# Vector-engine FFN steps folded into helpers, output-evacuation position moved, unused semaphore name dropped

A Trainium2 kernel in raw Bass, reviewed for correctness before it was run.

## The reference

~~~python
import numpy as np
import jax
import jax.numpy as jnp
def _softmax(x, axis=-1):
    return jax.nn.softmax(x, axis=axis)
def _gelu(x):
    return jax.nn.gelu(x, approximate=True)
def _silu(x):
    return jax.nn.silu(x)
def _sigmoid(x):
    return jax.nn.sigmoid(x)
def _layernorm(x, axis=-1, eps=1e-05):
    m = jnp.mean(x, axis=axis, keepdims=True)
    v = jnp.var(x, axis=axis, keepdims=True)
    return (x - m) / jnp.sqrt(v + eps)
def _scatter_add(tgt, idx, src, axis=0):
    return tgt.at[idx].add(src)
def _segment_sum(src, seg, n):
    return jax.ops.segment_sum(src, seg, n)
kernel_name = 'mk_xattn_ffn_d1_seqx_r2_706ed8'
def setup_inputs(seed: int=0):
    np.random.seed(seed)
    _w = jnp.asarray
    def _rec_inputs():
        import jax
        import jax.numpy as jnp
        _rk = jax.random.key(seed)
        x = -0.0002928 + 1 * jax.random.normal(jax.random.fold_in(_rk, 1), (8, 1024, 512), jnp.float32)
        _lenS = 1024 - jax.random.randint(jax.random.fold_in(_rk, 7), (8,), 0, max(1, 1024 // 4) + 1, jnp.int32)
        _lenS2 = 1024 - jax.random.randint(jax.random.fold_in(_rk, 8), (8,), 0, max(1, 1024 // 4) + 1, jnp.int32)
        _ctx_1024P = jax.random.normal(jax.random.fold_in(_rk, 11), (8, 16, 512), jnp.float32)
        _ctx_1024c = jax.random.dirichlet(jax.random.fold_in(_rk, 511), 0.3 * jnp.ones((16,), jnp.float32), (8, 1024))
        _ctx_1024t = jnp.einsum('bsk,bkd->bsd', _ctx_1024c, _ctx_1024P)
        _ctx_1024t = _ctx_1024t * jax.lax.rsqrt(jnp.mean(jnp.square(_ctx_1024t)) + 1e-12) * 0.953939
        ctx_1024 = -1.39393e-06 + 0.999914 * (_ctx_1024t + 0.3 * jax.random.normal(jax.random.fold_in(_rk, 611), (8, 1024, 512), jnp.float32))
        return (x, ctx_1024)
    x, ctx_1024 = _rec_inputs()
    def _L0_xattn_setup():
        import jax, jax.numpy as jnp
        import numpy as np
        B, S, D, NH = (2, 1024, 512, 8)
        DH = D // NH
        EPS = 1e-06
        LN_EPS = 1e-05
        def _mlstm_cell(q, k, v, igate_w, igate_b, fgate_w, fgate_b, ln_scale):
            Slen = q.shape[0]
            ifg = jnp.concatenate([q, k, v], axis=-1)
            ig = (ifg @ igate_w.T + igate_b).T
            fg = (ifg @ fgate_w.T + fgate_b).T
            qh = q.reshape(Slen, NH, DH).transpose(1, 0, 2)
            kh = k.reshape(Slen, NH, DH).transpose(1, 0, 2)
            vh = v.reshape(Slen, NH, DH).transpose(1, 0, 2)
            log_f = jax.nn.log_sigmoid(fg)
            cs = jnp.cumsum(log_f, axis=1)
            fg_mat = cs[:, :, None] - cs[:, None, :]
            mask = jnp.tril(jnp.ones((Slen, Slen), dtype=bool))
            log_fg_mat = jnp.where(mask, fg_mat, -jnp.inf)
            log_D = log_fg_mat + ig[:, None, :]
            max_log_D = jnp.max(log_D, axis=-1, keepdims=True)
            D_mat = jnp.exp(log_D - max_log_D)
            qk = jnp.einsum('hsd,htd->hst', qh, kh) / np.sqrt(DH)
            C = qk * D_mat
            normalizer = jnp.maximum(jnp.abs(C.sum(axis=-1, keepdims=True)), jnp.exp(-max_log_D))
            h = jnp.einsum('hst,htd->hsd', C / (normalizer + EPS), vh)
            h = h.transpose(1, 0, 2).reshape(Slen, D)
            mu = h.mean(axis=-1, keepdims=True)
            var = h.var(axis=-1, keepdims=True)
            return (h - mu) / jnp.sqrt(var + LN_EPS) * ln_scale
        key = jax.random.key(seed)
        ks = jax.random.split(key, 8)
        rnd = lambda k, sh, s=1.0: jax.random.normal(k, sh, dtype=jnp.float32) * s
        return {'q': rnd(ks[0], (B, S, D)), 'k': rnd(ks[1], (B, S, D)), 'v': rnd(ks[2], (B, S, D)), 'igate_w': rnd(ks[3], (NH, 3 * D), 0.02), 'igate_b': jnp.linspace(3.0, 6.0, NH, dtype=jnp.float32), 'fgate_w': rnd(ks[4], (NH, 3 * D), 0.02), 'fgate_b': rnd(ks[5], (NH,), 0.3162278), 'ln_scale': jnp.ones((D,), dtype=jnp.float32)}
    _L0_xattn_all = _L0_xattn_setup()
    _L0_xattn_in = {k: v for k, v in _L0_xattn_all.items() if k in ('igate_w', 'igate_b', 'fgate_w', 'fgate_b', 'ln_scale')}
    del _L0_xattn_all
    def _L0_ffn_setup():
        import jax, jax.numpy as jnp
        import numpy as np
        B, S, H, F, G = (8, 1024, 512, 2048, 128)
        EPS = 1e-05
        def _dequant(q, scales, g):
            K, N = q.shape
            w = (q.astype(jnp.float32) - 128.0).reshape(K // g, g, N) * scales[:, None, :]
            return w.reshape(K, N)
        key = jax.random.key(seed)
        ks = jax.random.split(key, 8)
        x = jax.random.normal(ks[0], (B, S, H), dtype=jnp.float32)
        ln_gamma = jnp.ones((H,), jnp.float32)
        ln_beta = jnp.zeros((H,), jnp.float32)
        fc1_q = jax.random.randint(ks[1], (H, F), 0, 128, dtype=jnp.int32)
        fc2_q = jax.random.randint(ks[2], (F, H), 0, 128, dtype=jnp.int32)
        fc1_scales = jax.random.uniform(ks[3], (H // G, F), jnp.float32) * 0.02 + 0.001
        fc2_scales = jax.random.uniform(ks[4], (F // G, H), jnp.float32) * 0.02 + 0.001
        fc1_bias = jax.random.normal(ks[5], (F,), jnp.float32) * 0.02
        fc2_bias = jax.random.normal(ks[6], (H,), jnp.float32) * 0.02
        return {'x': x, 'ln_gamma': ln_gamma, 'ln_beta': ln_beta, 'fc1_q': fc1_q, 'fc1_scales': fc1_scales, 'fc1_bias': fc1_bias, 'fc2_q': fc2_q, 'fc2_scales': fc2_scales, 'fc2_bias': fc2_bias}
    _L0_ffn_all = _L0_ffn_setup()
    _L0_ffn_in = {k: v for k, v in _L0_ffn_all.items() if k in ('ln_gamma', 'ln_beta', 'fc1_q', 'fc1_scales', 'fc1_bias', 'fc2_q', 'fc2_scales', 'fc2_bias')}
    del _L0_ffn_all
    return {'x': x, 'ctx_1024': ctx_1024, 'L0_xattn_igate_w': _L0_xattn_in['igate_w'], 'L0_xattn_igate_b': _L0_xattn_in['igate_b'], 'L0_xattn_fgate_w': _L0_xattn_in['fgate_w'], 'L0_xattn_fgate_b': _L0_xattn_in['fgate_b'], 'L0_xattn_ln_scale': _L0_xattn_in['ln_scale'], 'L0_ffn_ln_gamma': _L0_ffn_in['ln_gamma'], 'L0_ffn_ln_beta': _L0_ffn_in['ln_beta'], 'L0_ffn_fc1_q': _L0_ffn_in['fc1_q'], 'L0_ffn_fc1_scales': _L0_ffn_in['fc1_scales'], 'L0_ffn_fc1_bias': _L0_ffn_in['fc1_bias'], 'L0_ffn_fc2_q': _L0_ffn_in['fc2_q'], 'L0_ffn_fc2_scales': _L0_ffn_in['fc2_scales'], 'L0_ffn_fc2_bias': _L0_ffn_in['fc2_bias']}
def reference(x, ctx_1024, L0_xattn_igate_w, L0_xattn_igate_b, L0_xattn_fgate_w, L0_xattn_fgate_b, L0_xattn_ln_scale, L0_ffn_ln_gamma, L0_ffn_ln_beta, L0_ffn_fc1_q, L0_ffn_fc1_scales, L0_ffn_fc1_bias, L0_ffn_fc2_q, L0_ffn_fc2_scales, L0_ffn_fc2_bias):
    import jax
    import jax.numpy as jnp
    def _L0_xattn_ref(q, k, v, igate_w, igate_b, fgate_w, fgate_b, ln_scale):
        import jax, jax.numpy as jnp
        import numpy as np
        B, S, D, NH = (2, 1024, 512, 8)
        DH = D // NH
        EPS = 1e-06
        LN_EPS = 1e-05
        def _mlstm_cell(q, k, v, igate_w, igate_b, fgate_w, fgate_b, ln_scale):
            Slen = q.shape[0]
            ifg = jnp.concatenate([q, k, v], axis=-1)
            ig = (ifg @ igate_w.T + igate_b).T
            fg = (ifg @ fgate_w.T + fgate_b).T
            qh = q.reshape(Slen, NH, DH).transpose(1, 0, 2)
            kh = k.reshape(Slen, NH, DH).transpose(1, 0, 2)
            vh = v.reshape(Slen, NH, DH).transpose(1, 0, 2)
            log_f = jax.nn.log_sigmoid(fg)
            cs = jnp.cumsum(log_f, axis=1)
            fg_mat = cs[:, :, None] - cs[:, None, :]
            mask = jnp.tril(jnp.ones((Slen, Slen), dtype=bool))
            log_fg_mat = jnp.where(mask, fg_mat, -jnp.inf)
            log_D = log_fg_mat + ig[:, None, :]
            max_log_D = jnp.max(log_D, axis=-1, keepdims=True)
            D_mat = jnp.exp(log_D - max_log_D)
            qk = jnp.einsum('hsd,htd->hst', qh, kh) / np.sqrt(DH)
            C = qk * D_mat
            normalizer = jnp.maximum(jnp.abs(C.sum(axis=-1, keepdims=True)), jnp.exp(-max_log_D))
            h = jnp.einsum('hst,htd->hsd', C / (normalizer + EPS), vh)
            h = h.transpose(1, 0, 2).reshape(Slen, D)
            mu = h.mean(axis=-1, keepdims=True)
            var = h.var(axis=-1, keepdims=True)
            return (h - mu) / jnp.sqrt(var + LN_EPS) * ln_scale
        return jax.vmap(lambda qq, kk, vv: _mlstm_cell(qq, kk, vv, igate_w, igate_b, fgate_w, fgate_b, ln_scale))(q, k, v)
    def _L0_ffn_ref(x, ln_gamma, ln_beta, fc1_q, fc1_scales, fc1_bias, fc2_q, fc2_scales, fc2_bias):
        import jax, jax.numpy as jnp
        import numpy as np
        B, S, H, F, G = (8, 1024, 512, 2048, 128)
        EPS = 1e-05
        def _dequant(q, scales, g):
            K, N = q.shape
            w = (q.astype(jnp.float32) - 128.0).reshape(K // g, g, N) * scales[:, None, :]
            return w.reshape(K, N)
        residual = x
        mu = jnp.mean(x, axis=-1, keepdims=True)
        var = jnp.mean(jnp.square(x - mu), axis=-1, keepdims=True)
        h = (x - mu) * jax.lax.rsqrt(var + EPS) * ln_gamma + ln_beta
        hf = h.reshape(-1, H)
        w1 = _dequant(fc1_q, fc1_scales, G)
        y = hf @ w1 + fc1_bias
        y = jax.nn.silu(y)
        w2 = _dequant(fc2_q, fc2_scales, G)
        z = y @ w2 + fc2_bias
        return residual + 0.5 * z.reshape(residual.shape)
    x = x + _L0_xattn_ref(_layernorm(x, axis=-1), ctx_1024, ctx_1024, L0_xattn_igate_w, L0_xattn_igate_b, L0_xattn_fgate_w, L0_xattn_fgate_b, L0_xattn_ln_scale)
    x = x + _L0_ffn_ref(_layernorm(x, axis=-1), L0_ffn_ln_gamma, L0_ffn_ln_beta, L0_ffn_fc1_q, L0_ffn_fc1_scales, L0_ffn_fc1_bias, L0_ffn_fc2_q, L0_ffn_fc2_scales, L0_ffn_fc2_bias)
    return x
_drawn_inputs = setup_inputs
def setup_inputs(seed=0):
    import zlib
    import numpy as np
    out = dict(_drawn_inputs(seed))
    spreads = {'L0_xattn_ln_scale': (1.0, 0.2),
     'L0_ffn_ln_gamma': (1.0, 0.2),
     'L0_ffn_ln_beta': (0.0, 0.1)}
    factors = {}
    for name, (base, spread) in spreads.items():
        noise = np.random.default_rng([zlib.crc32(name.encode()), seed]).standard_normal(out[name].shape)
        drawn = base * np.exp(spread * noise) if base else spread * noise
        out[name] = jnp.asarray(drawn.astype(out[name].dtype))
    for name, factor in factors.items():
        out[name] = (out[name] * factor).astype(out[name].dtype)
    return out
~~~

## The kernel before

This version passed the check below.

Parts that the change does not touch are left out, as marked.

~~~python
from contextlib import ExitStack
import concourse.bass as bass
from concourse import mybir
P = 128
ALU = mybir.AluOpType
ACT = mybir.ActivationFunctionType
F32 = mybir.dt.float32
F32R = mybir.dt.float32r
I32 = mybir.dt.int32
LN_EPS = 1e-5
NORM_EPS = 1e-6
NEG = -1e30
ATANH = [0.33333130962, 0.20014333164, 0.13950958323, 0.14223834211]
LAG = 5
def build(nc, x, ctx, igate_w, igate_b, fgate_w, fgate_b, ln_scale, gamma, beta,
          q1, s1, b1, q2, s2, b2, out):
    B, S, D = x.shape
    NH = igate_w.shape[0]
    DH = D // NH
    PR = NH // 2
    KT = D // P
    F = q1.shape[1]
    NJ = F // P
    CB = S // P
    NG = B * CB
    HC = 4
    R = HC * P
    NU = NJ * NG // HC
    UB = NJ * CB // HC
    UPS = NJ // HC
    POS = 4 * UPS
    Z_POS = (9, 10, 11, 13)
    VW = DH + 1
    assert KT == PR and DH * 2 == P and UPS == 4
    xf = x.rearrange("b s d -> (b s) d")
    cf = ctx.rearrange("b s d -> (b s) d")
    of = out.rearrange("b s d -> (b s) d")
    resid = nc.dram_tensor("resid_scratch", [NG * P, D], F32, kind="Internal").ap()
    with ExitStack() as es:
        def sb(name, shape, dt=F32):
            return es.enter_context(nc.sbuf_tensor(name, shape, dt))
        def pb(name):
            return es.enter_context(nc.psum_tensor(name, [P, 512], F32))
        def sem(name):
            return es.enter_context(nc.semaphore(name))
        w1 = sb("w1", [P, KT, F], F32R)
        w2h = sb("w2h", [P, NJ, D], F32R)
        w2l = sb("w2l", [P, NJ, D], F32R)
        hstage = sb("hstage", [P, KT, P])
        hhi = sb("hhi", [P, 2, KT, R], F32R)
        hlo = sb("hlo", [P, 2, KT, R], F32R)
        ybuf = sb("ybuf", [P, 2, R])
        tbuf = sb("tbuf", [P, R])
        vhalf = sb("vhalf", [P, R])
        yhi = sb("yhi", [P, 4, R], F32R)
        ylo = sb("ylo", [P, 4, R], F32R)
        rin = sb("rin", [P, HC, D])
        xin = sb("xin", [P, 2, D])
        vaug = sb("vaug", [P, 2, PR, 2 * VW])
# ... lines 60 to 103 left out
        fac = sb("fac", [P, 4, NH])
        nrm = sb("nrm", [P, 2, NH])
        gwraw = [t[0:2 * NH, :] for t in (tbuf, vhalf, hx)]
        s1raw = ybuf[0:KT * NJ, 0, 0:P]
        bankA, bankB = pb("bankA"), pb("bankB")
        ypsum = [pb("ypsum0"), pb("ypsum1")]
        zpsum = [pb(f"zpsum{m}") for m in range(HC)]
        l_const, l_gw, l_bias, l_s1c = sem("l_const"), sem("l_gw"), sem("l_bias"), sem("l_s1c")
        l_q1, l_q2, l_s2 = [sem("l_q1_0"), sem("l_q1_1")], sem("l_q2"), sem("l_s2")
        l_x = [sem("l_x0"), sem("l_x1")]
        l_ctx = [sem("l_ctx0"), sem("l_ctx1")]
        l_rin = [sem(f"l_rin{m}") for m in range(HC)]
        st_r = sem("st_r")
        rin_left = [sem(f"rin_left{m}") for m in range(HC)]
        c_zero, c_ident, c_gwT, c_ready = sem("c_zero"), sem("c_ident"), sem("c_gwT"), sem("c_ready")
        c_sel, c_gcopy, c_wg, c_dve = sem("c_sel"), sem("c_gcopy"), sem("c_wg"), sem("c_dve")
        w_one, w_raw, w_hi, w_lo = sem("w_one"), sem("w_raw"), sem("w_hi"), sem("w_lo")
        names = ("x_mv x_eps x_rstd qn_ready qT_psum qT_ready kT_psum kT_ready gate_psum gate_ready "
                 "absf e_ready lf_ready cs_psum a_ready lfsum_ready aT_psum at_ready ats_ready "
                 "ahi_ready an_psum an_ready abc_psum argA argB masked d_ready ex_ready fac_ready kg_ready "
                 "inter_psum hint_raw hint_ready score_psum pA pB h_psum sum_ready nrm_a nrm_b nrm_c rec_ready "
                 "h_sum h_evac h_ready upd_psum st_a state_ready h_mv h_eps h_rstd hs_ready x1_ready o_mv o_eps o_rstd r_coef "
                 "r_a r_ready hn_ready hT_psum hT_ready hg_ready").split()
        s = {n: sem(n) for n in names}
        fc1_part, part_act, part_dve, v_ready, pre_ready, y_ready, yhi_ready, ylo_ready, fc2_part = (
            sem(n) for n in ("fc1_part", "part_act", "part_dve", "v_ready", "pre_ready", "y_ready", "yhi_ready",
                             "ylo_ready", "fc2_part"))
        hhi_ready, hlo_ready, z_free = sem("hhi_ready"), sem("hlo_ready"), sem("z_free")
        block = es.enter_context(nc.Block())
        def wait(eng, semaphore, value):
            if not isinstance(value, int) or value > 0:
                eng.wait_ge(semaphore, value)
        def count7(b, c):
            return (CB - 1) * (b + c // CB) + min(c % CB + 1, CB - 1)
        def chunk_in(b, c):
            return not isinstance(b, int) or 0 <= CB * b + c < NG
        def unit_in(b, u):
            return not isinstance(b, int) or 0 <= UB * b + u < NU
        def slots(eng, slot):
            for c in range(CB - 1):
                slot(0, c)
            with eng.Fori(1, B) as b:
                for c in range(-1, CB - 1):
# ... lines 147 to 149 left out
        def rows(eng, b, c):
            row = (CB * b + c) * P
            return bass.ds(row if isinstance(row, int) else eng.snap(row), P)
        def hv(t2d, e, w=DH):
            return t2d.rearrange("p (r e d) -> p r e d", e=2, d=w)[:, :, e, :]
# ... lines 155 to 160 left out
        def _(sp):
# ... lines 162 to 180 left out
            def slot(b, c):
                g = CB * b + c
                for pos in range(POS):
                    due, i = piece_at(b, c, pos, 0)
                    if due:
                        k, cols = w1_pieces[i]
                        wait(sp, w_one, i - 1)
                        sp.dma_start(rin[:, i % 2, :].bitcast(I32), q1[k * P:(k + 1) * P, cols]).then_inc(l_q1[i % 2], 16)
                    due, i = piece_at(b, c, pos, 1)
                    if due:
                        wait(sp, w_raw, i)
                        sp.dma_start(rin[:, 2, :].bitcast(I32), q2[i * P:(i + 1) * P, :]).then_inc(l_q2, 16)
                        sp.dma_start(rin[:, 3, :], s2[i:i + 1, :].broadcast_to([P, D])).then_inc(l_s2, 16)
                    if pos == 6 and chunk_in(b, c + 1) and not (isinstance(b, int) and g == 0):
                        src = rows(sp, b, c + 1)
                        wait(sp, s["cs_psum"], g + 1)
                        sp.dma_start(vaug[:, (c + 1) % 2, :, 1:1 + P],
                                     cf[src, :].rearrange("p (r d) -> p r d", d=P)
                                     ).then_inc(l_ctx[(c + 1) % 2], 16)
                        wait(sp, s["x1_ready"], g)
                        sp.dma_start(xin[:, (c + 1) % 2, :], xf[src, :]).then_inc(l_x[(c + 1) % 2], 16)
                    if pos == 15 and chunk_in(b, c - 1):
# ... lines 203 to 207 left out
                    if pos == 15 and c % HC == 1 and unit_in(b, UPS * (c - LAG) - NJ):
                        n = g // HC - 2 if isinstance(b, int) else 2 * b + c // HC - 2
                        for m in range(HC):
                            dst = rows(sp, b, c + m - LAG - HC)
                            wait(sp, z_free, HC * n + m + 1)
                            sp.dma_start(of[dst, :], rin[:, m, :]).then_inc(rin_left[m], 16)
                if c % HC == 0 and unit_in(b, UPS * (c + 1 - LAG) - NJ):
                    n = g // HC - 2 if isinstance(b, int) else 2 * b + c // HC - 2
                    for m in range(HC):
                        wait(sp, rin_left[m], 16 * (n + 1))
                        sp.dma_start(rin[:, m, :], resid[rows(sp, b, c + m - 2 * HC), :]).then_inc(l_rin[m], 16)
            slots(sp, slot)
            for m in range(HC):
                sp.wait_ge(rin_left[m], 16 * (NG // HC + 1))
        @block.gpsimd
        def _(pool):
# ... lines 224 to 248 left out
            def slot(b, c):
                g = CB * b + c
                for pos in range(POS):
# ... lines 252 to 254 left out
                    if pos % 4 == 3 and unit_in(b, u):
                        wait(pool, part_dve, 2 * (UB * b + u) + 2)
                        pool.tensor_tensor(ybuf[:, u % 2, :], ybuf[:, u % 2, :], vhalf[:, :], ALU.add
                                           ).then_inc(v_ready, 1)
# ... lines 259 to 262 left out
                    if pos == 0 and chunk_in(b, c - 1) and c % CB > 1:
                        st = state[:, :, :, :].rearrange("p r e w -> p r (e w)")
                        pool.tensor_tensor(st, st, fac[:, 2, 0:PR].unsqueeze(2).broadcast_to([P, PR, 2 * VW]), ALU.mult
                                           ).then_inc(s["st_a"], 1)
                    if pos == 2 and chunk_in(b, c - 1):
                        wait(pool, s["rec_ready"], g)
                        wait(pool, s["h_evac"], g)
                        for e in range(2):
                            last = pool.tensor_tensor(
                                hv(hx[:, :], e), hv(hx[:, :], e),
                                nrm[:, 1, e * PR:e * PR + PR].unsqueeze(2).broadcast_to([P, PR, DH]), ALU.mult)
                        last.then_inc(s["h_ready"], 1)
                    if pos % 4 == 2 and unit_in(b, u - 1):
                        wait(pool, yhi_ready, UB * b + u)
                        pool.tensor_tensor(ylo[:, (u - 1) % 4, :], ybuf[:, (u - 1) % 2, :],
                                          yhi[:, (u - 1) % 4, :].bitcast(F32), ALU.subtract).then_inc(ylo_ready, 1)
# ... lines 279 to 283 left out
                    if pos == 13 and chunk_in(b, c):
# ... lines 285 to 298 left out
                        if c % CB != CB - 1:
                            wait(pool, s["upd_psum"], count7(b, c - 1))
                            wait(pool, s["fac_ready"], g + 1)
                            for e in range(2):
# ... lines 303 to 306 left out
                    if pos == 14:
                        if chunk_in(b, c - 1):
                            wait(pool, s["r_a"], g)
                            pool.tensor_tensor(hx[:, :], hx[:, :], b2h[:, :], ALU.add).then_inc(s["r_ready"], 1)
            slots(pool, slot)
        @block.scalar
        def _(act):
# ... lines 314 to 316 left out
            act.activation(wg[:, KT:2 * KT, :].rearrange("p k h -> p (k h)"),
                           bankA[:, KT * 2 * NH:2 * KT * 2 * NH], ACT.Copy).then_inc(c_gcopy, 1)
            act.activation(s1c[:, :], bankB[:, 0:KT * NJ], ACT.Copy).then_inc(c_gcopy, 1)
            def slot(b, c):
                g = CB * b + c
                for pos in range(POS):
                    u = UPS * (c - LAG) + pos // 4
                    j = u % NJ
                    if pos % 4 == 0 and unit_in(b, u):
                        U = UB * b + u
                        wait(act, fc1_part, 4 * U + 1)
                        wait(act, ylo_ready, U - 1)
                        act.activation(ybuf[:, u % 2, :], ypsum[0][:, :], ACT.Identity, bias=b1c[:, j:j + 1],
                                       scale=s1c[:, j:j + 1]).then_inc(part_act, 1)
                    if pos % 4 == 1 and unit_in(b, u - 1):
                        U = UB * b + u - 1
                        wait(act, v_ready, U + 1)
                        wait(act, y_ready, U)
                        act.activation(tbuf[:, :], ybuf[:, (u - 1) % 2, :], ACT.Tanh, scale=0.5).then_inc(pre_ready, 1)
                    if pos % 4 == 2 and unit_in(b, u):
                        U = UB * b + u
                        wait(act, fc1_part, 4 * U + 3)
                        wait(act, v_ready, U)
                        act.activation(vhalf[:, :], ypsum[0][:, :], ACT.Copy,
                                       scale=s1c[:, 2 * NJ + j:2 * NJ + j + 1]).then_inc(part_act, 1)
                    due, i = piece_at(b, c, pos, 3)
                    if due:
# ... lines 344 to 348 left out
                    if due:
                        act.wait_ge(w_raw, i + 1)
                        act.activation(w2h[:, i, :], ybuf[:, i % 2, :], ACT.Copy).then_inc(w_hi, 1)
                    if pos == 0 and chunk_in(b, c):
                        wait(act, s["qT_psum"], g + 1)
# ... lines 354 to 369 left out
                    if pos == 11 and chunk_in(b, c - 1):
                        wait(act, s["r_coef"], g)
                        wait(act, s["hn_ready"], g)
                        act.activation(hx[:, :], hx[:, :], ACT.Identity, bias=omv[:, 7:8], scale=omv[:, 6:7]
                                       ).then_inc(s["r_a"], 1)
                    if pos == 11 and chunk_in(b, c - 1):
# ... lines 376 to 383 left out
                        if k == 0:
                            wait(act, fc1_part, 4 * NJ * (n - 1))
                        act.activation(hhi[:, n_par, :, k * P:(k + 1) * P], hstage[:, :, :], ACT.Copy
                                       ).then_inc(hhi_ready, 1)
# ... lines 388 to 394 left out
                    if pos % 4 == 2 and unit_in(b, u - 1):
                        U = UB * b + u - 1
                        wait(act, fc2_part, 4 * (U - 3))
                        wait(act, y_ready, U + 1)
                        act.activation(yhi[:, (u - 1) % 4, :], ybuf[:, (u - 1) % 2, :], ACT.Copy
                                       ).then_inc(yhi_ready, 1)
# ... lines 401 to 405 left out
        def _(dve):
            def mean_var(src, st, mv, mvs, eps, value, scale=1.0):
# ... lines 408 to 410 left out
                wait(dve, mvs, value)
                dve.tensor_scalar(mv[:, 2:3], mv[:, 1:2], LN_EPS, scale, ALU.add, ALU.mult).then_inc(eps, 1)
            def x_stats(b, c):
                g = CB * b + c
# ... lines 415 to 428 left out
            for e in range(2):
                dve.tensor_copy(gbias[:, :].rearrange("p (g e r) -> p g e r", g=2, e=2)[:, :, e, :],
                                gbraw[:, :].rearrange("p (g r e) -> p g r e", g=2, e=2)[:, :, :, e]).then_inc(c_dve, 1)
            dve.tensor_scalar(b2h[:, :], b2h[:, :], 0.5, None, ALU.mult).then_inc(c_dve, 1)
            dve.wait_ge(c_gcopy, 3)
            dve.tensor_tensor(wg[:, KT:2 * KT, :].rearrange("p k h -> p (k h)"),
                              wg[:, KT:2 * KT, :].rearrange("p k h -> p (k h)"),
                              bankA[:, 2 * KT * 2 * NH:3 * KT * 2 * NH], ALU.add).then_inc(c_wg, 1)
            q_norm(0, 0)
            def log1p(value):
# ... lines 439 to 455 left out
                dve.scalar_tensor_tensor(out=lf[:, :], in0=acc, scalar=-2.0, in1=gtmp[:, 0, :], op0=ALU.mult,
                                         op1=ALU.add).then_inc(s["lf_ready"], 1)
            def h_of_chunk(v):
                banks = [bank[:, 0:PR * VW].rearrange("p (r w) -> p r w", w=VW) for bank in (bankA, bankB)]
# ... lines 460 to 466 left out
                for e in range(2):
                    last = dve.tensor_tensor(hv(hx[:, :], e), banks[e][:, :, 1 - e:1 - e + DH],
                                             hint[:, :, e, 1 - e:1 - e + DH], ALU.add)
                last.then_inc(s["h_evac"], 1)
                wait(dve, s["sum_ready"], v)
                dve.scalar_tensor_tensor(out=nrm[:, 0, :], in0=nrm[:, 1, :], scalar=-1.0, in1=fac[:, 3, :],
                                         op0=ALU.mult, op1=ALU.max).then_inc(s["nrm_a"], 1)
                wait(dve, s["nrm_a"], v)
                dve.tensor_tensor(nrm[:, 0, :], nrm[:, 0, :], nrm[:, 1, :], ALU.max).then_inc(s["nrm_b"], 1)
                wait(dve, s["nrm_b"], v)
                dve.tensor_scalar(nrm[:, 0, :], nrm[:, 0, :], NORM_EPS, None, ALU.add).then_inc(s["nrm_c"], 1)
                wait(dve, s["nrm_c"], v)
                dve.reciprocal(nrm[:, 1, :], nrm[:, 0, :]).then_inc(s["rec_ready"], 1)
            def update_state(b, c):
                later = (c - 1) % CB != 0
                if later:
                    wait(dve, s["st_a"], (CB - 2) * (b + (c - 1) // CB) + (c - 1) % CB)
                wait(dve, s["upd_psum"], count7(b, c - 1))
                for e in range(2):
                    ps = slice(e * DH, e * DH + DH)
                    new = bankB[ps, 0:PR * VW].rearrange("p (r w) -> p r w", w=VW)
                    if later:
                        last = dve.tensor_tensor(state[ps, :, e, :], state[ps, :, e, :], new, ALU.add)
                    else:
                        last = dve.tensor_copy(state[ps, :, e, :], new)
                last.then_inc(s["state_ready"], 1)
            def exponents(b, c):
                g, first = CB * b + c, c % CB == 0
                wait(dve, s["abc_psum"], g + 1)
                for e, (bank, done) in enumerate(((bankA, s["argA"]), (bankB, s["argB"]))):
                    bv = bank[:, :].rearrange("p (r t) -> p r t", t=P)
                    hs = slice(e * PR, e * PR + PR)
                    dve.tensor_copy(mnew[:, c % 2, hs], bv[:, :, P - 1])
                    dve.tensor_tensor(dmat[:, e, :, :], acol[:, hs].unsqueeze(2).broadcast_to([P, PR, P]),
                                      bv, ALU.subtract).then_inc(done, 1)
                mprev = minit[:, :] if first else mnew[:, (c + 1) % 2, :]
                wait(dve, s["argB"], g + 1)
                wait(dve, s["an_ready"], g + 1)
                dve.tensor_tensor(ex[:, 0, :], mprev, an[:, :], ALU.subtract)
                dve.tensor_tensor(ex[:, 1, :], acol[:, :], mnew[:, c % 2, :], ALU.subtract)
                for e in range(2):
                    ps, hs = slice(e * DH, e * DH + DH), slice(e * PR, e * PR + PR)
                    dve.tensor_tensor(ex[ps, 2, 0:PR], mprev[ps, hs], mnew[ps, c % 2, hs], ALU.subtract)
                dve.scalar_tensor_tensor(out=ex[:, 3, :], in0=cs[:, :], scalar=-1.0, in1=an[:, :],
                                         op0=ALU.mult, op1=ALU.subtract).then_inc(s["ex_ready"], 1)
            def slot(b, c):
                g = CB * b + c
                first = c % CB == 0
                for pos in range(POS):
                    u = UPS * (c - LAG) + pos // 4
                    j = u % NJ
                    if pos % 4 == 1 and unit_in(b, u):
                        U = UB * b + u
                        wait(dve, fc1_part, 4 * U + 2)
                        wait(dve, part_act, 2 * U + 1)
                        dve.scalar_tensor_tensor(out=ybuf[:, u % 2, :], in0=ypsum[1][:, :],
                                                 scalar=s1c[:, NJ + j:NJ + j + 1], in1=ybuf[:, u % 2, :],
                                                 op0=ALU.mult, op1=ALU.add).then_inc(part_dve, 1)
                    if pos == 5 and unit_in(b, u - 1):
                        wait(dve, pre_ready, UB * b + u)
                        dve.scalar_tensor_tensor(out=ybuf[:, (u - 1) % 2, :], in0=tbuf[:, :], scalar=1.0,
                                                 in1=ybuf[:, (u - 1) % 2, :], op0=ALU.add, op1=ALU.mult
                                                 ).then_inc(y_ready, 1)
                    if pos in (3, 11, 15) and unit_in(b, u):
                        U = UB * b + u
                        wait(dve, fc1_part, 4 * U + 4)
                        wait(dve, part_act, 2 * U + 2)
                        dve.scalar_tensor_tensor(out=vhalf[:, :], in0=ypsum[1][:, :],
                                                 scalar=s1c[:, 3 * NJ + j:3 * NJ + j + 1], in1=vhalf[:, :],
                                                 op0=ALU.mult, op1=ALU.add).then_inc(part_dve, 1)
                    due, i = piece_at(b, c, pos, 4)
                    if due:
                        wait(dve, l_q2, 16 * (i + 1))
                        wait(dve, l_s2, 16 * (i + 1))
                        wait(dve, w_hi, i - 1)
                        dve.scalar_tensor_tensor(out=ybuf[:, i % 2, :], in0=rin[:, 2, :].bitcast(I32), scalar=-128.0,
                                                 in1=rin[:, 3, :], op0=ALU.add, op1=ALU.mult).then_inc(w_raw, 1)
                    due, i = piece_at(b, c, pos, 6)
                    if due:
                        wait(dve, w_hi, i + 1)
                        dve.tensor_tensor(w2l[:, i, :], ybuf[:, i % 2, :], w2h[:, i, :].bitcast(F32), ALU.subtract
                                          ).then_inc(w_lo, 1)
                        if i == NJ - 1:
                            for m in range(HC):
                                dve.drain().then_inc(rin_left[m], 16)
                    if pos == 0 and chunk_in(b, c):
                        wait(dve, s["kT_psum"], g + 1)
                        dve.tensor_copy(kT[:, :, :].rearrange("p r t -> p (r t)"), bankB[:, :]).then_inc(s["kT_ready"], 1)
                    if pos == 2 and chunk_in(b, c - 1):
                        h_of_chunk(g)
                    if pos == 3 and chunk_in(b, c - 1) and c % CB != 0:
                        update_state(b, c)
                    if pos == 3 and chunk_in(b, c - 1):
                        wait(dve, s["h_ready"], g)
                        mean_var(hx[:, :], hst, hmv, s["h_mv"], s["h_eps"], g)
                    if pos == 3 and chunk_in(b, c):
                        wait(dve, s["gate_psum"], g + 1)
                        dve.tensor_tensor(gate[:, :], bankA[:, 0:2 * NH], gbias[:, :], ALU.add
                                          ).then_inc(s["gate_ready"], 1)
                        wait(dve, s["gate_ready"], g + 1)
                        dve.scalar_tensor_tensor(out=ser[:, 0, :], in0=gate[:, NH:2 * NH], scalar=-1.0,
                                                 in1=gate[:, NH:2 * NH], op0=ALU.mult, op1=ALU.max
                                                 ).then_inc(s["absf"], 1)
                        dve.tensor_scalar(gtmp[:, 0, :], gate[:, NH:2 * NH], 0.0, None, ALU.min)
                    if pos == 4 and chunk_in(b, c - 1):
                        dve.scalar_tensor_tensor(out=hx[:, :], in0=hx[:, :], scalar=hmv[:, 0:1], in1=lnsc[:, :],
                                                 op0=ALU.subtract, op1=ALU.mult).then_inc(s["hs_ready"], 1)
                    if pos == 4 and chunk_in(b, c):
                        log1p(g + 1)
                    if pos == 5 and chunk_in(b, c - 1):
                        wait(dve, s["hs_ready"], g)
                        wait(dve, s["h_rstd"], g)
                        dve.scalar_tensor_tensor(out=hx[:, :], in0=hx[:, :], scalar=hmv[:, 3:4],
                                                 in1=xin[:, (c - 1) % 2, :], op0=ALU.mult, op1=ALU.add
                                                 ).then_inc(s["x1_ready"], 1)
                    if pos == 6 and chunk_in(b, c):
                        wait(dve, s["cs_psum"], g + 1)
                        dve.tensor_copy(cs[:, :], bankA[:, 0:NH])
                        dve.tensor_tensor(acol[:, :], gate[:, 0:NH], bankA[:, 0:NH], ALU.subtract
                                          ).then_inc(s["a_ready"], 1)
                        if first:
                            dve.tensor_copy(lfsum[:, :], lf[:, :]).then_inc(s["lfsum_ready"], 1)
                        else:
                            dve.tensor_tensor(lfsum[:, :], lfsum[:, :], lf[:, :], ALU.add
                                              ).then_inc(s["lfsum_ready"], 1)
                    if pos == 6 and unit_in(b, u):
                        U = UB * b + u
                        wait(dve, fc1_part, 4 * U + 4)
                        wait(dve, part_act, 2 * U + 2)
                        dve.scalar_tensor_tensor(out=vhalf[:, :], in0=ypsum[1][:, :],
                                                 scalar=s1c[:, 3 * NJ + j:3 * NJ + j + 1], in1=vhalf[:, :],
                                                 op0=ALU.mult, op1=ALU.add).then_inc(part_dve, 1)
                    if pos == 6 and chunk_in(b, c - 1):
                        wait(dve, s["x1_ready"], g)
                        dve.bn_stats(ost[:, :], hx[:, :])
                        dve.drain()
                        dve.bn_aggr(omv[:, 0:2], ost[:, :]).then_inc(s["o_mv"], 1)
                        wait(dve, s["o_mv"], g)
                        dve.tensor_scalar(omv[:, 2:3], omv[:, 1:2], LN_EPS, None, ALU.add)
                        dve.tensor_scalar(omv[:, 3:4], omv[:, 1:2], 1.0 + LN_EPS, LN_EPS ** 2, ALU.mult, ALU.add
                                          ).then_inc(s["o_eps"], 1)
                    if pos == 8 and chunk_in(b, c):
                        wait(dve, s["aT_psum"], g + 1)
                        init = NEG if first else at[:, (c + 1) % 2, P - 1:P]
                        dve.tensor_tensor_scan(at[:, c % 2, :], bankB[0:NH, 0:P],
                                               minit[0:NH, 0:1].broadcast_to([NH, P]), init, ALU.max,
                                               ALU.max).then_inc(s["at_ready"], 1)
                        wait(dve, s["at_ready"], g + 1)
                        dve.tensor_copy(ats[0:NH, :], at[:, c % 2, :]).then_inc(s["ahi_ready"], 1)
                        wait(dve, s["ahi_ready"], g + 1)
                        dve.tensor_tensor(ats[32:32 + NH, :], at[:, c % 2, :], ats[0:NH, :].bitcast(F32),
                                          ALU.subtract).then_inc(s["ats_ready"], 1)
                    if pos == 8 and chunk_in(b, c - 1):
                        wait(dve, s["o_rstd"], g)
                        dve.tensor_scalar(omv[:, 6:7], omv[:, 4:5], 1.0, None, ALU.add)
                        dve.tensor_scalar(omv[:, 7:8], omv[:, 0:1], omv[:, 4:5], -1.0, ALU.mult, ALU.mult
                                          ).then_inc(s["r_coef"], 1)
                        wait(dve, s["hT_psum"], g - 1)
                        dve.tensor_scalar(hn[:, :], hx[:, :], omv[:, 0:1], omv[:, 5:6], ALU.subtract, ALU.mult
                                          ).then_inc(s["hn_ready"], 1)
                    if pos == 10 and chunk_in(b, c):
                        wait(dve, s["an_psum"], g + 1)
                        dve.tensor_copy(an[:, :], bankB[:, 0:NH]).then_inc(s["an_ready"], 1)
                    if pos == 10 and chunk_in(b, c + 1):
                        x_stats(b, c + 1)
                    if pos == 12 and chunk_in(b, c):
                        exponents(b, c)
                    if pos == 13 and chunk_in(b, c + 1):
                        q_norm(b, c + 1)
                    if pos in (1, 9, 13) and unit_in(b, u - 1):
                        wait(dve, pre_ready, UB * b + u)
                        dve.scalar_tensor_tensor(out=ybuf[:, (u - 1) % 2, :], in0=tbuf[:, :], scalar=1.0,
                                                 in1=ybuf[:, (u - 1) % 2, :], op0=ALU.add, op1=ALU.mult
                                                 ).then_inc(y_ready, 1)
                    if pos == 13 and chunk_in(b, c - 1):
                        k, n_par = (c - 1) % HC, (c - 1) // HC % 2
                        wait(dve, hhi_ready, g)
                        dve.tensor_tensor(hlo[:, n_par, :, k * P:(k + 1) * P], hstage[:, :, :],
                                          hhi[:, n_par, :, k * P:(k + 1) * P].bitcast(F32), ALU.subtract
                                          ).then_inc(hlo_ready, 1)
                    if pos == 14 and chunk_in(b, c):
                        wait(dve, s["d_ready"], g + 1)
                        wait(dve, s["score_psum"], g + 1)
                        for e, (bank, done) in enumerate(((bankA, s["pA"]), (bankB, s["pB"]))):
                            dv = dmat[:, e, :, :].rearrange("p r t -> p (r t)")
                            dve.tensor_tensor(dv, dv, bank[:, :], ALU.mult).then_inc(done, 1)
                    if pos in Z_POS and c % HC == 1 and unit_in(b, UPS * (c - LAG) - NJ):
                        n = 2 * b + c // HC - 2
                        for m in (Z_POS.index(pos),):
                            wait(dve, l_rin[m], 16 * (n + 1))
                            wait(dve, fc2_part, HC * (NJ * (n + 1) - 1) + m + 1)
                            dve.scalar_tensor_tensor(out=rin[:, m, :], in0=zpsum[m][:, :], scalar=0.25,
                                                     in1=rin[:, m, :], op0=ALU.mult, op1=ALU.add
                                                     ).then_inc(z_free, 1)
            slots(dve, slot)
        @block.tensor
        def _(pe):
            pe.wait_ge(c_ident, 1)
            pe.wait_ge(l_gw, 12 * 16)
            for k in range(3 * KT):
                last = pe.transpose(bankA[:, k * 2 * NH:(k + 1) * 2 * NH], gwraw[k // KT][:, k % KT * P:(k % KT + 1) * P],
                                    ident[0:2 * NH, 0:2 * NH])
            pe.wait_ge(l_s1c, 16)
            pe.transpose(bankB[:, 0:KT * NJ], s1raw, ident[0:KT * NJ, 0:KT * NJ]).then_inc(c_gwT, 1)
            pe.wait_ge(c_ready, 7)
            pe.wait_ge(c_dve, 6)
            pe.wait_ge(c_gcopy, 3)
            pe.wait_ge(c_wg, 1)
            def fc1(b, u, k):
                U, j, n = UB * b + u, u % NJ, 2 * b + u // NJ
                wait(pe, part_act if k % 2 == 0 else part_dve, 2 * U + k // 2)
                if j == 0 and k == 0:
                    if isinstance(U, int) and U == 0:
                        pe.wait_ge(w_one, NJ)
                    wait(pe, hhi_ready, HC * (n + 1))
                    wait(pe, hlo_ready, HC * (n + 1))
                for ht in (hhi, hlo):
                    last = pe.matmul(ypsum[k % 2][:, :], w1[:, k, j * P:(j + 1) * P], ht[:, u // NJ % 2, k, :],
                                     start=ht is hhi, stop=ht is hlo)
                last.then_inc(fc1_part, 1)
            def fc2(b, u, m):
                U, j, n = UB * b + u, u % NJ, 2 * b + u // NJ
# ... lines 689 to 693 left out
                if j == 0:
                    wait(pe, z_free, HC * (n - 1) + m + 1)
                ms = slice(m * P, (m + 1) * P)
                for t, (yt, wt) in enumerate(((yhi, w2h), (yhi, w2l), (ylo, w2h))):
                    last = pe.matmul(zpsum[m][:, :], yt[:, u % 4, ms], wt[:, j, :],
                                     start=(j == 0 and t == 0), stop=(j == NJ - 1 and t == 2))
                last.then_inc(fc2_part, 1)
            def slot(b, c):
                g = CB * b + c
                front, back = chunk_in(b, c), chunk_in(b, c - 1)
                banks = (bankA, bankB)
                for pos in range(POS):
# ... lines 706 to 736 left out
                    if pos == 3 and back and c % CB != 0:
                        wait(pe, s["h_evac"], g)
                        wait(pe, s["kg_ready"], count7(b, c - 1))
                        for pr in range(PR):
                            for e in range(2):
                                h0 = (2 * pr + e) * DH
                                last = pe.matmul(bankB[e * DH:e * DH + DH, pr * VW:(pr + 1) * VW],
                                                 kg[:, h0:h0 + DH],
                                                 vaug[:, (c - 1) % 2, pr, e * VW:(e + 1) * VW],
                                                 start=True, stop=True)
                        last.then_inc(s["upd_psum"], 1)
                    if pos == 3 and front:
                        wait(pe, s["h_evac"], g)
                        wait(pe, s["qT_ready"], g + 1)
                        wait(pe, s["kT_ready"], g + 1)
# ... lines 752 to 756 left out
                    if pos == 5 and front and c % CB != 0:
                        wait(pe, s["gate_ready"], g + 1)
                        wait(pe, s["state_ready"], count7(b, c - 1))
                        for pr in range(PR):
                            k = pr % (PR // 2)
# ... lines 762 to 808 left out
_INS = ['x', 'ctx_1024', 'L0_xattn_igate_w', 'L0_xattn_igate_b', 'L0_xattn_fgate_w', 'L0_xattn_fgate_b',
        'L0_xattn_ln_scale', 'L0_ffn_ln_gamma', 'L0_ffn_ln_beta', 'L0_ffn_fc1_q', 'L0_ffn_fc1_scales',
        'L0_ffn_fc1_bias', 'L0_ffn_fc2_q', 'L0_ffn_fc2_scales', 'L0_ffn_fc2_bias']
def kernel(**inputs):
# ... lines 813 to 818 left out
    for name in _INS:
        a = _np.ascontiguousarray(inputs[name])
        arrays[f"in_{name}_dram"] = a
        args.append(nc.dram_tensor(f"in_{name}_dram", a.shape, _mybir.dt.from_np(a.dtype), kind="ExternalInput").ap())
    shape = tuple(inputs['x'].shape)
    args.append(nc.dram_tensor("out_0_dram", shape, F32, kind="ExternalOutput").ap())
# ... lines 825 to 828 left out
~~~

## The change

The edit tidies the vector engine's program in the fused mLSTM and FFN kernel. The three copies of the fc1 partial-sum step become `add_part(b, u, k)`, and the two copies of the SiLU product become `two_silu(b, u)`. The fourth FFN output bank is now evacuated one position earlier, at 12, so that the four evacuations sit at consecutive positions. A semaphore name with no remaining use leaves the list, and a one-element loop around the evacuation becomes a plain assignment.

~~~diff
--- before.py
+++ after.py
@@ -28,9 +28,9 @@
     NU = NJ * NG // HC
     UB = NJ * CB // HC
     UPS = NJ // HC
     POS = 4 * UPS
-    Z_POS = (9, 10, 11, 13)
+    Z_POS = (9, 10, 11, 12)
     VW = DH + 1
     assert KT == PR and DH * 2 == P and UPS == 4
     xf = x.rearrange("b s d -> (b s) d")
     cf = ctx.rearrange("b s d -> (b s) d")
@@ -121,9 +121,9 @@
         names = ("x_mv x_eps x_rstd qn_ready qT_psum qT_ready kT_psum kT_ready gate_psum gate_ready "
                  "absf e_ready lf_ready cs_psum a_ready lfsum_ready aT_psum at_ready ats_ready "
                  "ahi_ready an_psum an_ready abc_psum argA argB masked d_ready ex_ready fac_ready kg_ready "
                  "inter_psum hint_raw hint_ready score_psum pA pB h_psum sum_ready nrm_a nrm_b nrm_c rec_ready "
-                 "h_sum h_evac h_ready upd_psum st_a state_ready h_mv h_eps h_rstd hs_ready x1_ready o_mv o_eps o_rstd r_coef "
+                 "h_evac h_ready upd_psum st_a state_ready h_mv h_eps h_rstd hs_ready x1_ready o_mv o_eps o_rstd r_coef "
                  "r_a r_ready hn_ready hT_psum hT_ready hg_ready").split()
         s = {n: sem(n) for n in names}
         fc1_part, part_act, part_dve, v_ready, pre_ready, y_ready, yhi_ready, ylo_ready, fc2_part = (
             sem(n) for n in ("fc1_part", "part_act", "part_dve", "v_ready", "pre_ready", "y_ready", "yhi_ready",
@@ -508,33 +508,31 @@
                     ps, hs = slice(e * DH, e * DH + DH), slice(e * PR, e * PR + PR)
                     dve.tensor_tensor(ex[ps, 2, 0:PR], mprev[ps, hs], mnew[ps, c % 2, hs], ALU.subtract)
                 dve.scalar_tensor_tensor(out=ex[:, 3, :], in0=cs[:, :], scalar=-1.0, in1=an[:, :],
                                          op0=ALU.mult, op1=ALU.subtract).then_inc(s["ex_ready"], 1)
+            def add_part(b, u, k):
+                U, j = UB * b + u, u % NJ
+                acc = ybuf[:, u % 2, :] if k == 1 else vhalf[:, :]
+                wait(dve, fc1_part, 4 * U + k + 1)
+                wait(dve, part_act, 2 * U + (k + 1) // 2)
+                dve.scalar_tensor_tensor(out=acc, in0=ypsum[1][:, :], scalar=s1c[:, k * NJ + j:k * NJ + j + 1], in1=acc,
+                                         op0=ALU.mult, op1=ALU.add).then_inc(part_dve, 1)
+            def two_silu(b, u):
+                y = ybuf[:, u % 2, :]
+                wait(dve, pre_ready, UB * b + u + 1)
+                dve.scalar_tensor_tensor(out=y, in0=tbuf[:, :], scalar=1.0, in1=y, op0=ALU.add, op1=ALU.mult
+                                         ).then_inc(y_ready, 1)
             def slot(b, c):
                 g = CB * b + c
                 first = c % CB == 0
                 for pos in range(POS):
                     u = UPS * (c - LAG) + pos // 4
-                    j = u % NJ
                     if pos % 4 == 1 and unit_in(b, u):
-                        U = UB * b + u
-                        wait(dve, fc1_part, 4 * U + 2)
-                        wait(dve, part_act, 2 * U + 1)
-                        dve.scalar_tensor_tensor(out=ybuf[:, u % 2, :], in0=ypsum[1][:, :],
-                                                 scalar=s1c[:, NJ + j:NJ + j + 1], in1=ybuf[:, u % 2, :],
-                                                 op0=ALU.mult, op1=ALU.add).then_inc(part_dve, 1)
+                        add_part(b, u, 1)
+                    if pos in (3, 11, 15) and unit_in(b, u):
+                        add_part(b, u, 3)
                     if pos == 5 and unit_in(b, u - 1):
-                        wait(dve, pre_ready, UB * b + u)
-                        dve.scalar_tensor_tensor(out=ybuf[:, (u - 1) % 2, :], in0=tbuf[:, :], scalar=1.0,
-                                                 in1=ybuf[:, (u - 1) % 2, :], op0=ALU.add, op1=ALU.mult
-                                                 ).then_inc(y_ready, 1)
-                    if pos in (3, 11, 15) and unit_in(b, u):
-                        U = UB * b + u
-                        wait(dve, fc1_part, 4 * U + 4)
-                        wait(dve, part_act, 2 * U + 2)
-                        dve.scalar_tensor_tensor(out=vhalf[:, :], in0=ypsum[1][:, :],
-                                                 scalar=s1c[:, 3 * NJ + j:3 * NJ + j + 1], in1=vhalf[:, :],
-                                                 op0=ALU.mult, op1=ALU.add).then_inc(part_dve, 1)
+                        two_silu(b, u - 1)
                     due, i = piece_at(b, c, pos, 4)
                     if due:
                         wait(dve, l_q2, 16 * (i + 1))
                         wait(dve, l_s2, 16 * (i + 1))
@@ -589,14 +587,9 @@
                         else:
                             dve.tensor_tensor(lfsum[:, :], lfsum[:, :], lf[:, :], ALU.add
                                               ).then_inc(s["lfsum_ready"], 1)
                     if pos == 6 and unit_in(b, u):
-                        U = UB * b + u
-                        wait(dve, fc1_part, 4 * U + 4)
-                        wait(dve, part_act, 2 * U + 2)
-                        dve.scalar_tensor_tensor(out=vhalf[:, :], in0=ypsum[1][:, :],
-                                                 scalar=s1c[:, 3 * NJ + j:3 * NJ + j + 1], in1=vhalf[:, :],
-                                                 op0=ALU.mult, op1=ALU.add).then_inc(part_dve, 1)
+                        add_part(b, u, 3)
                     if pos == 6 and chunk_in(b, c - 1):
                         wait(dve, s["x1_ready"], g)
                         dve.bn_stats(ost[:, :], hx[:, :])
                         dve.drain()
@@ -633,12 +626,9 @@
                         exponents(b, c)
                     if pos == 13 and chunk_in(b, c + 1):
                         q_norm(b, c + 1)
                     if pos in (1, 9, 13) and unit_in(b, u - 1):
-                        wait(dve, pre_ready, UB * b + u)
-                        dve.scalar_tensor_tensor(out=ybuf[:, (u - 1) % 2, :], in0=tbuf[:, :], scalar=1.0,
-                                                 in1=ybuf[:, (u - 1) % 2, :], op0=ALU.add, op1=ALU.mult
-                                                 ).then_inc(y_ready, 1)
+                        two_silu(b, u - 1)
                     if pos == 13 and chunk_in(b, c - 1):
                         k, n_par = (c - 1) % HC, (c - 1) // HC % 2
                         wait(dve, hhi_ready, g)
                         dve.tensor_tensor(hlo[:, n_par, :, k * P:(k + 1) * P], hstage[:, :, :],
@@ -651,14 +641,13 @@
                             dv = dmat[:, e, :, :].rearrange("p r t -> p (r t)")
                             dve.tensor_tensor(dv, dv, bank[:, :], ALU.mult).then_inc(done, 1)
                     if pos in Z_POS and c % HC == 1 and unit_in(b, UPS * (c - LAG) - NJ):
                         n = 2 * b + c // HC - 2
-                        for m in (Z_POS.index(pos),):
-                            wait(dve, l_rin[m], 16 * (n + 1))
-                            wait(dve, fc2_part, HC * (NJ * (n + 1) - 1) + m + 1)
-                            dve.scalar_tensor_tensor(out=rin[:, m, :], in0=zpsum[m][:, :], scalar=0.25,
-                                                     in1=rin[:, m, :], op0=ALU.mult, op1=ALU.add
-                                                     ).then_inc(z_free, 1)
+                        m = Z_POS.index(pos)
+                        wait(dve, l_rin[m], 16 * (n + 1))
+                        wait(dve, fc2_part, HC * (NJ * (n + 1) - 1) + m + 1)
+                        dve.scalar_tensor_tensor(out=rin[:, m, :], in0=zpsum[m][:, :], scalar=0.25,
+                                                 in1=rin[:, m, :], op0=ALU.mult, op1=ALU.add).then_inc(z_free, 1)
             slots(dve, slot)
         @block.tensor
         def _(pe):
             pe.wait_ge(c_ident, 1)
~~~

## The check

The check is the build for the chip, then a run in the instruction-level simulator with its race detector on. The run must end, and the outputs must be finite and agree with the reference within bounds. The ways it can end:

A. it passes
B. a data race: two accesses to the same memory (SBUF, PSUM or DRAM) that nothing orders, a PSUM bank conflict among them
C. a semaphore race: a wait that different increments can meet, or an increment or clear that is not ordered with a wait and can change what the wait sees
D. deadlock or hang: instructions wait on each other for ever, whether the build finds the cycle, the simulator stops, or the run times out
E. NaN or inf turns up in an output or on the way
F. wrong values: finite, but they differ from the reference by more than the check allows
G. a read of memory that was never written or still holds another tile's data, or an access out of bounds
H. the build refuses the kernel: no space, an operand or instruction that the hardware rules do not allow, or a check of the builder such as low-precision accumulation
I. the chip stops the program with an error

## The review, before the run

**`add_part`.**
- For `k == 1` it waits for `fc1_part` at 4U+2 and `part_act` at 2U+1. It reads `s1c` column NJ+j and accumulates into `ybuf[:, u % 2, :]`.
- For `k == 3` the waits are 4U+4 and 2U+2, the column is 3*NJ+j, and the accumulator is `vhalf`.
- Each value equals the expanded text it replaces. Both cases read `ypsum[1]`, which is right because fc1 writes `ypsum[k % 2]`.
- Calls remain at pos%4==1, at 3, 11 and 15, and at 6 in place of 7. That is two `part_dve` increments per unit, in the order k=1 then k=3, as the pool's wait for `2 * (UB * b + u) + 2` needs.

**`two_silu`.** Callers pass `u - 1`, so the wait becomes UB*b+(u-1)+1 = UB*b+u, the old value. The buffer is `ybuf[:, (u - 1) % 2, :]`, as before. Positions 1, 5, 9 and 13 give one `y_ready` per unit.

**Order within a position.** The block for (3, 11, 15) now stands before the pos-5 block. No position satisfies both, so the instruction order is unchanged. At 5, add_part(k=1) still precedes the SiLU step.

**Names.** `j` was removed from the vector `slot`, and no remaining line there uses it; `add_part` computes its own. `h_sum` appears in no visible use. The `h_of_chunk` chain uses `sum_ready`, `nrm_a`, `nrm_b`, `nrm_c`, `rec_ready` and `h_evac`. A use in an omitted line would raise a KeyError at build. That residual risk is small.

**`Z_POS` 13 → 12.** This is the only change in instruction order and deserves the least trust.
- For m=3 the vector engine now waits for the final `fc2_part` after `exponents` at 12. It no longer first runs `add_part(k=1)`, `q_norm`, `two_silu` and the `hlo` subtraction of 13. A deadlock through the `fc2_part` wait needs PE to wait on one of those, directly or through another engine, before it issues that fc2.
- The last unit of group n is u=-17 when c=1. Its `y_ready` comes at pos 1, and its `yhi` and `ylo` at pos 2.
- Evacuations of m=0..2 at 9, 10 and 11 already worked. They fit an fc2 lag of three units, with the last unit's m at pos 8+m and m=3 at 11. The PE lines that fix the lag are omitted.
- PE's fc1 at pos 11 needs `part_dve` from vector pos 9. At 12 it needs `part_act` from scalar pos 10. At 13 it needs `part_dve` from vector pos 11. The first fc1 wait on a vector step of pos 13 is k=3 at pos 15.
- Score matmuls overwrite bankA and bankB after `argA` and `argB`, which `exponents` raises before the moved wait. Even an fc2 issued late in PE pos 12 would be reachable.

**`zpsum[3]`.** PE writes it and the vector engine reads it after `wait(dve, fc2_part, HC * (NJ * (n + 1) - 1) + m + 1)`. The next group's first write waits for `z_free` at `HC * (n - 1) + m + 1`. The Trainium skill's PSUM page says that two engines in one bank and quadrant raise a collision error. These two waits exclude that.

**`rin[3]`.** The load raises `l_rin[3]`, issued at the end of slot c=0, and the evacuation waits for it. The store waits for `z_free` at HC*n+4, and the next load waits for `rin_left[3]`. Increments still come in the order m=0..3, so cumulative counts keep their meaning.

**Lost transitive order.** Waiters on the fourth `z_free` no longer learn that vector pos 13 is finished. `hlo` has its own `hlo_ready`. The partial sums have `part_dve`, and SiLU has `y_ready`. The evacuation runs in one slot of four, so other slots could not have relied on it.

**Loop ends.** The first evacuation is b=1, c=1 with n=0, and the last is b=8, c=5 with n=15. That gives 64 `z_free` increments and 16 stores per m, which with the one drain meets `16 * (NG // HC + 1)`.

**Numerics.** Operands and operation order within each result are unchanged.

Chances: A 93, B 1.5, C 0.5, D 3, E 0.2, F 0.5, G 0.2, H 1, I 0.1.

Forecast: A

## The result

The version passed the check.

## Which parts matter

Each of these was run through the same check:

- the change without its part at lines 517 to 536 (from `j = u % NJ`) of the kernel before: passed the check
- the change without its part at lines 637 to 660 (from `wait(dve, pre_ready, UB * b + u)`) of the kernel before: passed the check

## Why

The only change in the order of instructions is `Z_POS = (9, 10, 11, 12)`. Everything else rewrites the same instructions in the same order, with the same operands and waits.

**Evacuation of the fourth bank.**
- Two waits hold it wherever it stands in the vector stream: `wait(dve, l_rin[m], 16 * (n + 1))` and `wait(dve, fc2_part, HC * (NJ * (n + 1) - 1) + m + 1)`.
- PE's next group starts each bank behind `wait(pe, z_free, HC * (n - 1) + m + 1)`. The store of `rin[:, m, :]` starts behind `wait(sp, z_free, HC * n + m + 1)`.
- The main risk left in the move was therefore a deadlock: PE, directly or through another engine, having to pass a vector step of position 13 before issuing the last fc2 of m=3.
- The visible fc1 waits do not require this. The wait at `j == 0 and k == 0` on `hlo_ready` asks for `HC * (n + 1)`. At c=1 that is 8b and at c=5 it is 8b+4, which position 13 of the slot before (c=0 or c=4) has already supplied.
- `exponents` stands before the evacuation at 12, so `argA` and `argB` are raised before the moved wait.
- Positions must be distinct. With (9, 10, 11, 11), `m = Z_POS.index(pos)` would never give 3. The store's wait for the fourth `z_free` of the first group would then never be met (not run).

**`add_part`.**
- For k=1 the waits are 4U+2 and 2U+1, and for k=3 they are 4U+4 and 2U+2.
- The rounding in `2 * U + (k + 1) // 2` matters. With `k // 2`, the k=1 call would wait only for 2U, and no wait in the helper would order scalar's write of `ybuf[:, u % 2, :]` before the vector engine's accumulation. The `fc1_part` wait orders PE, not scalar. That would be a race wherever no other wait happens to order the two (not run).

**`two_silu`.**
- The helper waits for `UB * b + u + 1` and is called with `u - 1`, which gives the old count and the old buffer.
- Calling it with `u` would hang. In the vector stream the wait at position 5 would stand before `add_part(b, u, 3)` at position 6.
- The vector engine would wait for `pre_ready`. Scalar's Tanh would wait for `v_ready`, and the pool would wait for the second `part_dve` of that unit, which the vector engine had not reached (not run).

**Names.** The build finished, so no omitted line looks up `h_sum` in a way that fails. The visible vector `slot` no longer uses `j`.

**What the runs show.** The version passed. It also passed with lines 517 to 536 left as they were, and with lines 637 to 660 left as they were. In those regions the expanded and the helper forms are interchangeable for this check.

Neither reduced run undoes `Z_POS`. The kernel before passed with 13, and all three later runs passed with 12.

**Not settled.** The PE lines that place fc2 and any wait on `qn_ready` are left out above. That fc2 for m=3 is issued at position 11 is therefore an inference. Only the pass shows that no PE wait closes a cycle. Whether the move changes the run time is not shown.

## On a chip

No chip run is shown. The Trainium skill's PSUM page says that two engines in one bank and quadrant at once raise a collision error, and by the code the `fc2_part` and `z_free` waits keep PE and the vector engine apart in `zpsum`. Whether engine timing on a chip exposes an ordering that the simulator did not is left open by everything shown.

## The review in hindsight

The forecast was right. The deciding step was to separate the rewrite from the reordering: the counts of `add_part` and `two_silu` were put back into numbers, and `Z_POS` was named as "the only change in instruction order". The largest remaining risk was then named as a deadlock through the moved wait.

There is one real gap. The review lists `q_norm` and the `hlo` subtraction among the steps now behind the wait and says a deadlock needs PE to wait on one of them. It then traces the inputs of the last fc2, the fc1 partial-sum waits and the score matmuls, but no PE wait on either of those two steps.

The `hlo_ready` wait could have been closed from visible code. Each slot that evacuates, except the last, also starts a new fc1 group, and that group's wait of 8b at c=1 or 8b+4 at c=5 is met by position 13 of the slot before. The wait on `qn_ready` lies in left-out lines and could not be checked.

The fc2 lag of three units was also inferred, from the positions of the other evacuations. The review said that the lines fixing it are omitted.

## What to carry to other kernels

When repeated steps are folded into a helper, put every old call site's numbers through the new formula: semaphore counts, scalar columns, buffer parity and whether the caller passes u or u - 1. When a blocking wait moves earlier in an engine's stream, list the steps it now precedes and show for each that the producer of the awaited count needs none of them, directly or through another engine. Check first whether a reduced run undoes the risky part at all: here none restored the old position, so the three passes show that the new position passes and none isolates its effect.
